# A change to a kernel

A Trainium2 kernel in Tile. Each change is traced through the code before it is run; then its result is given, and at the end why.

## The reference

~~~python
import numpy as np
import jax
import jax.numpy as jnp
def _softmax(x, axis=-1):
    return jax.nn.softmax(x, axis=axis)
def _gelu(x):
    return jax.nn.gelu(x, approximate=True)
def _silu(x):
    return jax.nn.silu(x)
def _sigmoid(x):
    return jax.nn.sigmoid(x)
def _layernorm(x, axis=-1, eps=1e-05):
    m = jnp.mean(x, axis=axis, keepdims=True)
    v = jnp.var(x, axis=axis, keepdims=True)
    return (x - m) / jnp.sqrt(v + eps)
def _scatter_add(tgt, idx, src, axis=0):
    return tgt.at[idx].add(src)
def _segment_sum(src, seg, n):
    return jax.ops.segment_sum(src, seg, n)
kernel_name = 'mk_adaln_d1_jaxref_r8_f3fc06'
def setup_inputs(seed: int=0):
    np.random.seed(seed)
    _w = jnp.asarray
    def _L0_attn_setup():
        import jax, jax.numpy as jnp
        import numpy as np
        D = 128
        M = 16
        H = D // M
        EPS = 1e-05
        def _rmsnorm(x, w, eps=EPS):
            var = jnp.mean(jnp.square(x), axis=-1, keepdims=True)
            return x * jax.lax.rsqrt(var + eps) * w
        key = jax.random.key(seed)
        ks = jax.random.split(key, 5)
        B, T = (4, 128)
        x = jax.random.normal(ks[0], (B, T, D), dtype=jnp.float32)
        norm_w = jnp.ones((D,), dtype=jnp.float32)
        s = 1.0 / np.sqrt(D)
        W_v = jax.random.uniform(ks[1], (D, D), dtype=jnp.float32, minval=-s, maxval=s)
        W_a = jax.random.uniform(ks[2], (H * M * (M + 1), D), dtype=jnp.float32, minval=-s, maxval=s)
        W_out = jax.random.uniform(ks[3], (D, D), dtype=jnp.float32, minval=-s, maxval=s)
        return {'x': x, 'norm_w': norm_w, 'W_v': W_v, 'W_a': W_a, 'W_out': W_out}
    _L0_attn_in = _L0_attn_setup()
    def _L0_ffn_setup():
        import jax, jax.numpy as jnp
        import numpy as np
        SWIGLU_ALPHA = 1.702
        SWIGLU_LIMIT = 7.0
        TOP_K = 4
        key = jax.random.key(seed)
        k = jax.random.split(key, 5)
        B, S, D, E, I = (2, 128, 128, 8, 256)
        return {'hidden_states': jax.random.normal(k[0], (B, S, D), dtype=jnp.float32), 'router_weight': jax.random.normal(k[1], (E, D), dtype=jnp.float32) * 0.02, 'router_bias': jnp.zeros((E,), dtype=jnp.float32), 'gate_up_proj': jax.random.normal(k[2], (E, 2 * I, D), dtype=jnp.float32) * 0.02, 'gate_up_proj_bias': jnp.zeros((E, 2 * I), dtype=jnp.float32), 'down_proj': jax.random.normal(k[3], (E, D, I), dtype=jnp.float32) * 0.02, 'down_proj_bias': jnp.zeros((E, D), dtype=jnp.float32)}
    _L0_ffn_in = _L0_ffn_setup()
    _L0_c = _w((lambda *s: np.random.randn(*s).astype(np.float32) * 0.05)(8, 128))
    _L0_wmod = _w((lambda *s: np.random.randn(*s).astype(np.float32) * 0.05)(128, 6 * 128) * 128 ** (-0.5))
    _d = {'L0_attn_x': _L0_attn_in['x'], 'L0_attn_norm_w': _L0_attn_in['norm_w'], 'L0_attn_W_v': _L0_attn_in['W_v'], 'L0_attn_W_a': _L0_attn_in['W_a'], 'L0_attn_W_out': _L0_attn_in['W_out'], 'L0_ffn_router_weight': _L0_ffn_in['router_weight'], 'L0_ffn_router_bias': _L0_ffn_in['router_bias'], 'L0_ffn_gate_up_proj': _L0_ffn_in['gate_up_proj'], 'L0_ffn_gate_up_proj_bias': _L0_ffn_in['gate_up_proj_bias'], 'L0_ffn_down_proj': _L0_ffn_in['down_proj'], 'L0_ffn_down_proj_bias': _L0_ffn_in['down_proj_bias'], 'L0_c': _L0_c, 'L0_wmod': _L0_wmod}
    _x0 = _d['L0_attn_x']
    _d['L0_attn_x'] = jax.random.normal(jax.random.fold_in(jax.random.key(seed), 1), (8, 512, 128), dtype=_x0.dtype)
    del _x0
    return _d
def reference(L0_attn_x, L0_attn_norm_w, L0_attn_W_v, L0_attn_W_a, L0_attn_W_out, L0_ffn_router_weight, L0_ffn_router_bias, L0_ffn_gate_up_proj, L0_ffn_gate_up_proj_bias, L0_ffn_down_proj, L0_ffn_down_proj_bias, L0_c, L0_wmod):
    def _L0_attn_ref(x, norm_w, W_v, W_a, W_out):
        import jax, jax.numpy as jnp
        import numpy as np
        D = 128
        M = 16
        H = D // M
        EPS = 1e-05
        def _rmsnorm(x, w, eps=EPS):
            var = jnp.mean(jnp.square(x), axis=-1, keepdims=True)
            return x * jax.lax.rsqrt(var + eps) * w
        B, T, _ = x.shape
        h = _rmsnorm(x, norm_w)
        v = (h @ W_v.T).reshape(B, T, H, M)
        gate_logits = (h @ W_a.T).reshape(B, T, H, M, M + 1)
        gates = jax.nn.softmax(gate_logits, axis=-1)
        a0 = gates[..., 0]
        A = gates[..., 1:]
        A_t = jnp.moveaxis(A, 1, 0)
        u_t = jnp.moveaxis(a0 * v, 1, 0)
        def step(state, inp):
            At, ut = inp
            new = jnp.einsum('bhij,bhj->bhi', At, state) + ut
            return (new, new)
        init = jnp.zeros((B, H, M), dtype=x.dtype)
        _, ys = jax.lax.scan(step, init, (A_t, u_t))
        h_out = jnp.moveaxis(ys, 0, 1).reshape(B, T, D)
        return x + h_out @ W_out.T
    def _L0_ffn_ref(hidden_states, router_weight, router_bias, gate_up_proj, gate_up_proj_bias, down_proj, down_proj_bias):
        import jax, jax.numpy as jnp
        import numpy as np
        SWIGLU_ALPHA = 1.702
        SWIGLU_LIMIT = 7.0
        TOP_K = 4
        B, S, D = hidden_states.shape
        E = router_weight.shape[0]
        x = hidden_states.reshape(-1, D)
        N = x.shape[0]
        logits = x @ router_weight.T + router_bias
        topk_logits, topk_idx = jax.lax.top_k(logits, TOP_K)
        topk_w = jax.nn.softmax(topk_logits.astype(jnp.float32), axis=-1)
        combine = jnp.zeros((N, E), dtype=jnp.float32)
        combine = combine.at[jnp.arange(N)[:, None], topk_idx].set(topk_w)
        gate_up = jnp.einsum('nd,ejd->nej', x, gate_up_proj) + gate_up_proj_bias
        gate, up = jnp.split(gate_up, 2, axis=-1)
        gate = jnp.minimum(gate, SWIGLU_LIMIT)
        up = jnp.clip(up, -SWIGLU_LIMIT, SWIGLU_LIMIT)
        act = (up + 1.0) * gate * jax.nn.sigmoid(SWIGLU_ALPHA * gate)
        out = jnp.einsum('nei,edi->ned', act, down_proj) + down_proj_bias
        y = jnp.einsum('ned,ne->nd', out, combine.astype(out.dtype))
        return y.reshape(B, S, D)
    x = L0_attn_x
    mod = (_silu(L0_c) @ L0_wmod).reshape(L0_c.shape[0], 6, 1, -1)
    sa, ca, ga, sb, cb, gb = (mod[:, 0], mod[:, 1], mod[:, 2], mod[:, 3], mod[:, 4], mod[:, 5])
    ga = (2 * (ga >= 0) - 1) * jnp.maximum(jnp.abs(ga), 0.25)
    gb = (2 * (gb >= 0) - 1) * jnp.maximum(jnp.abs(gb), 0.25)
    h = _layernorm(x, axis=-1) * (1 + ca) + sa
    x = x + ga * _L0_attn_ref(h, L0_attn_norm_w, L0_attn_W_v, L0_attn_W_a, L0_attn_W_out)
    h = _layernorm(x, axis=-1) * (1 + cb) + sb
    x = x + gb * _L0_ffn_ref(h, L0_ffn_router_weight, L0_ffn_router_bias, L0_ffn_gate_up_proj, L0_ffn_gate_up_proj_bias, L0_ffn_down_proj, L0_ffn_down_proj_bias)
    return x
_drawn_inputs = setup_inputs
def setup_inputs(seed=0):
    import zlib
    import numpy as np
    out = dict(_drawn_inputs(seed))
    spreads = {'L0_attn_norm_w': (1.0, 0.6),
     'L0_ffn_router_bias': (0.0, 0.8),
     'L0_ffn_gate_up_proj_bias': (0.0, 0.8),
     'L0_ffn_down_proj_bias': (0.0, 0.69)}
    factors = {'L0_attn_W_v': 7.575,
     'L0_attn_W_a': 8.0,
     'L0_attn_W_out': 7.306,
     'L0_ffn_router_weight': 6.153,
     'L0_ffn_gate_up_proj': 8.0,
     'L0_ffn_down_proj': 8.0}
    for name, (base, spread) in spreads.items():
        noise = np.random.default_rng([zlib.crc32(name.encode()), seed]).standard_normal(out[name].shape)
        drawn = base * np.exp(spread * noise) if base else spread * noise
        out[name] = jnp.asarray(drawn.astype(out[name].dtype))
    for name, factor in factors.items():
        out[name] = (out[name] * factor).astype(out[name].dtype)
    return out
~~~

## The kernel

This version passes the check below.

~~~python
import math
from contextlib import ExitStack
import concourse.bass as bass
import concourse.tile as tile
from concourse import mybir
from concourse.masks import make_identity
from concourse._compat import with_exitstack
F32 = mybir.dt.float32
AF = mybir.ActivationFunctionType
ALU = mybir.AluOpType
AX = mybir.AxisListType
P = 128
EPS = 1e-5
ALPHA = 1.702
LIMIT = 7.0
TOP_K = 4
SILU_MAX = ALPHA * LIMIT / (1.0 + math.exp(-ALPHA * LIMIT))
@with_exitstack
def adaln_block_kernel(
    ctx: ExitStack,
    tc: tile.TileContext,
    x: bass.AP,
    norm_w: bass.AP,
    wa_t: bass.AP,
    wv_t: bass.AP,
    wo_t: bass.AP,
    rw_t: bass.AP,
    r_bias: bass.AP,
    gu_t: bass.AP,
    gu_bias: bass.AP,
    dn_t: bass.AP,
    dn_bias: bass.AP,
    c_in: bass.AP,
    w_mod: bass.AP,
    out: bass.AP,
):
    nc = tc.nc
    B, T, D = x.shape
    H, M = 8, 16
    J = M + 1
    E = rw_t.shape[1]
    I = dn_t.shape[1]
    IC = I // P
    TQ = P // B
    NCH = T // (2 * TQ)
    CW = 2 * P
    NP = NCH * TQ
    NS = NCH // 2
    NW = 2 * CW
    GP = 2
    GW = GP * B
    NG = TQ // GP
    const = ctx.enter_context(tc.tile_pool(name="const", bufs=1))
    xs_p = ctx.enter_context(tc.tile_pool(name="xs", bufs=9))
    tok = ctx.enter_context(tc.tile_pool(name="tok", bufs=2))
    lg_p = ctx.enter_context(tc.tile_pool(name="lg", bufs=3))
    et_p = ctx.enter_context(tc.tile_pool(name="et", bufs=2))
    scan_p = ctx.enter_context(tc.tile_pool(name="scan", bufs=2))
    ffn_p = ctx.enter_context(tc.tile_pool(name="ffn", bufs=2))
    small = ctx.enter_context(tc.tile_pool(name="small", bufs=2))
    dram = ctx.enter_context(tc.tile_pool(name="dram", bufs=2, space=bass.MemoryType.DRAM))
    PS = bass.MemoryType.PSUM
    ps_s = ctx.enter_context(tc.tile_pool(name="ps_s", bufs=2, space=PS))
    ps_mm = ctx.enter_context(tc.tile_pool(name="ps_mm", bufs=2, space=PS))
    ps_gt = ctx.enter_context(tc.tile_pool(name="ps_gt", bufs=2, space=PS))
    ps_dn = ctx.enter_context(tc.tile_pool(name="ps_dn", bufs=1, space=PS))
    ps_misc = ctx.enter_context(tc.tile_pool(name="ps_misc", bufs=1, space=PS))
    def misc_psum(name):
        return ps_misc.tile([P, 512], F32, tag="misc", name=name)
    c_sb = const.tile([B, D], F32, name="c_sb")
    nc.sync.dma_start(c_sb, c_in)
    wmod_sb = ffn_p.tile([P, 6 * D], F32, tag="wB", name="wmod_sb", bufs=1)
    nc.scalar.dma_start(wmod_sb, w_mod)
    xs = {}
    def load_x(c):
        xs[c] = xs_p.tile([P, 2, D], F32, tag="x", name=f"x{c}")
        src = x.rearrange("b (c q k) d -> c k q b d", q=TQ, k=2)
        for k in range(2):
            nc.sync.dma_start(xs[c][:, k, :], src[c, k])
    load_x(0)
    load_x(1)
    nw_sb = const.tile([P, 1], F32, name="nw_sb")
    nc.sync.dma_start(nw_sb, norm_w)
    wav = const.tile([P, (J + 1) * P], F32, name="wav")
    wa_raw = lg_p.tile([P, P, J], F32, tag="L", name="wa_raw")
    nc.scalar.dma_start(wa_raw[:, : P // 2, :], wa_t[:, : P // 2 * J])
    nc.scalar.dma_start(wa_raw[:, P // 2 :, :], wa_t[:, P // 2 * J :])
    nc.scalar.dma_start(wav[:, J * P :], wv_t)
    load_x(2)
    wo_sb = const.tile([P, D], F32, name="wo_sb")
    nc.sync.dma_start(wo_sb, wo_t)
    rw_sb = const.tile([P, E], F32, name="rw_sb")
    nc.scalar.dma_start(rw_sb, rw_t)
    rb_sb = const.tile([P, E], F32, name="rb_sb")
    nc.scalar.dma_start(rb_sb, r_bias.to_broadcast([P, E]))
    gub_sb = const.tile([P, E, 2 * IC], F32, name="gub_sb")
    nc.scalar.dma_start(gub_sb, gu_bias.rearrange("p (e j) -> p e j", e=E))
    dnb_sb = const.tile([E, D], F32, name="dnb_sb")
    nc.scalar.dma_start(dnb_sb, dn_bias)
    gu_sb = const.tile([P, E, 2 * I], F32, name="gu_sb")
    nc.scalar.dma_start(gu_sb, gu_t.rearrange("p (e j) -> p e j", e=E))
    dn_sb = const.tile([P, E * IC, D], F32, name="dn_sb")
    nc.scalar.dma_start(dn_sb, dn_t.rearrange("e (ic p) d -> p (e ic) d", p=P))
    ident = const.tile([P, P], F32, name="ident")
    make_identity(nc, ident)
    same = const.tile([P, P], F32, name="same")
    nc.gpsimd.memset(same, 1.0)
    same3 = same.rearrange("p (h k) -> p h k", k=M)
    nc.gpsimd.affine_select(
        out=same3, in_=same3, compare_op=ALU.is_ge, fill=0.0, base=0,
        pattern=[[-M, H], [0, M]], channel_multiplier=1,
    )
    nc.gpsimd.affine_select(
        out=same3, in_=same3, compare_op=ALU.is_ge, fill=0.0, base=M - 1,
        pattern=[[M, H], [0, M]], channel_multiplier=-1,
    )
    head = const.tile([H, P], F32, name="head")
    nc.gpsimd.memset(head, 1.0)
    head3 = head.rearrange("p (h k) -> p h k", k=M)
    nc.gpsimd.affine_select(
        out=head3, in_=head3, compare_op=ALU.is_equal, fill=0.0, base=0,
        pattern=[[-1, H], [0, M]], channel_multiplier=1,
    )
    state0 = const.tile([P, B], F32, name="state0")
    nc.gpsimd.memset(state0, 0.0)
    mhalf = const.tile([P, 2], F32, name="mhalf")
    nc.gpsimd.memset(mhalf, -0.5)
    lower = const.tile([P, E, E], F32, name="lower")
    nc.gpsimd.memset(lower, 1.0)
    nc.gpsimd.affine_select(
        out=lower, in_=lower, compare_op=ALU.is_gt, fill=0.0, base=0,
        pattern=[[1, E], [-1, E]], channel_multiplier=0,
    )
    mod = const.tile([P, 6, D], F32, name="mod")
    def modulation():
        sil = small.tile([B, D], F32, tag="sil", name="sil", bufs=1)
        nc.scalar.activation(sil, c_sb, AF.Silu)
        psil = misc_psum("psil")
        nc.tensor.transpose(psil[:, :B], sil, ident[:B, :B])
        silT = tok.tile([P, TQ, B], F32, tag="hn", name="silT")
        nc.vector.tensor_copy(silT, psil[:, :B].unsqueeze(1).to_broadcast([P, TQ, B]))
        for half in range(2):
            pmod = misc_psum(f"pmod{half}")
            nc.tensor.matmul(
                pmod[:, : 3 * D],
                silT.rearrange("p t b -> p (t b)"),
                wmod_sb[:, half * 3 * D : (half + 1) * 3 * D],
                start=True, stop=True,
            )
            m3 = mod[:, 3 * half : 3 * half + 3, :]
            nc.scalar.copy(m3.rearrange("p a d -> p (a d)"), pmod[:, : 3 * D])
            nc.vector.tensor_scalar(m3[:, 1, :], m3[:, 1, :], 1.0, None, ALU.add)
            sgn = tok.tile([P, D], F32, tag="sgn", name=f"sgn{half}", bufs=1)
            nc.vector.tensor_scalar(sgn, m3[:, 2, :], 0.0, 2.0, ALU.is_ge, ALU.mult)
            mag = tok.tile([P, D], F32, tag="mag", name=f"mag{half}", bufs=1)
            nc.vector.scalar_tensor_tensor(mag, m3[:, 2, :], -1.0, m3[:, 2, :], ALU.mult, ALU.max)
            nc.vector.tensor_scalar(mag, mag, 0.25, None, ALU.max)
            nc.vector.scalar_tensor_tensor(m3[:, 2, :], sgn, -1.0, mag, ALU.add, ALU.mult)
    def gate_weights(i):
        cols = slice(i * P // 2, (i + 1) * P // 2)
        nc.vector.tensor_copy(
            wav[:, : J * P].rearrange("p (j c) -> p j c", c=P)[:, :, cols],
            wa_raw[:, cols, :].rearrange("p c j -> p j c"),
        )
    ub1_sb = const.tile([P, E, IC], F32, name="ub1_sb")
    gb_sb = const.tile([P, E, IC], F32, name="gb_sb")
    def biases():
        nc.vector.tensor_scalar(ub1_sb, gub_sb[:, :, IC:], 1.0, None, ALU.add)
        nc.vector.tensor_scalar(gb_sb, gub_sb[:, :, :IC], ALPHA, None, ALU.mult)
    def mod_row(i):
        return mod[:, i, :].unsqueeze(1).to_broadcast([P, 2, D])
    todo = {}
    def at(slot, fn, *args, o=5):
        todo.setdefault((slot, o), []).append((fn, args))
    def ln_stats(d, src, tag):
        d["mv"] = small.tile([P, 2, 2], F32, tag="mv" + tag, name="mv" + tag)
        for k in range(2):
            st = small.tile([P, 6], F32, tag="st" + tag, name="st" + tag)
            nc.vector.bn_stats(st, src[:, k, :])
            nc.vector.bn_aggr(d["mv"][:, k, :], st)
        rs = small.tile([P, 2], F32, tag="rs" + tag, name="rs" + tag)
        nc.gpsimd.tensor_scalar(rs, d["mv"][:, :, 1], EPS, None, ALU.add)
        nc.gpsimd.tensor_tensor(rs, rs, mhalf, ALU.pow)
        d["rs"] = rs
    def ln_apply(d, dst, src, tag):
        nm = small.tile([P, 2], F32, tag="nm" + tag, name="nm" + tag)
        nc.vector.scalar_tensor_tensor(
            nm, d["mv"][:, :, 0], -1.0, d["rs"], ALU.mult, ALU.mult
        )
        for k in range(2):
            nc.scalar.activation(
                dst[:, k, :], src[:, k, :], AF.Identity,
                bias=nm[:, k : k + 1], scale=d["rs"][:, k : k + 1],
            )
    def ln_mod(dst, scale_i, shift_i):
        nc.gpsimd.tensor_tensor(dst, dst, mod_row(scale_i), ALU.mult)
        nc.gpsimd.tensor_tensor(dst, dst, mod_row(shift_i), ALU.add)
    G = {}
    def g_ln(c):
        G[c] = g = {}
        ln_stats(g, xs[c], "a")
    def g_h(c):
        g = G[c]
        g["h"] = tok.tile([P, 2, D], F32, tag="h", name=f"h{c}")
        ln_apply(g, g["h"], xs[c], "a")
    def g_mod(c):
        ln_mod(G[c]["h"], 1, 0)
    def g_sq(c):
        g = G[c]
        ms = small.tile([P, 2], F32, tag="ms", name=f"ms{c}")
        for k in range(2):
            sq = tok.tile([P, D], F32, tag="sq", name=f"sq{c}_{k}", bufs=1)
            nc.scalar.activation(sq, g["h"][:, k, :], AF.Square, accum_out=ms[:, k : k + 1])
        rr = small.tile([P, 2], F32, tag="rr", name=f"rr{c}")
        nc.gpsimd.tensor_scalar(rr, ms, 1.0 / D, EPS, ALU.mult, ALU.add)
        nc.gpsimd.tensor_tensor(rr, rr, mhalf, ALU.pow)
        g["rr"] = rr
    def g_hn(c):
        g = G[c]
        g["hn"] = tok.tile([P, 2, D], F32, tag="hn", name=f"hn{c}")
        for k in range(2):
            nc.scalar.activation(
                g["hn"][:, k, :], g["h"][:, k, :], AF.Copy, scale=g["rr"][:, k : k + 1]
            )
    def g_tr(c):
        g = G[c]
        ph = misc_psum(f"ph{c}")
        for k in range(2):
            nc.tensor.transpose(ph[:, k * P : (k + 1) * P], g["hn"][:, k, :], ident)
        g["hnT"] = tok.tile([P, CW], F32, tag="hnT", name=f"hnT{c}")
        nc.scalar.activation(g["hnT"], ph[:, :CW], AF.Copy, scale=nw_sb)
    def g_xg(c):
        g = G[c]
        nc.gpsimd.tensor_tensor(g["h"], g["h"], mod_row(2), ALU.mult)
        nc.gpsimd.tensor_tensor(xs[c], xs[c], g["h"], ALU.add)
    def g_mm(c, b):
        g = G[c]
        if b == 0:
            g["L"] = lg_p.tile([P, J + 1, CW], F32, tag="L", name=f"L{c}")
        pg = ps_mm.tile([P, 2, CW], F32, tag="mm", name=f"pg{c}_{b}")
        for jj in range(2):
            j = 2 * b + jj
            nc.tensor.matmul(
                pg[:, jj, :], wav[:, j * P : (j + 1) * P], g["hnT"], start=True, stop=True
            )
        nc.scalar.copy(g["L"][:, 2 * b : 2 * b + 2, :], pg)
    def half(p, i=None, n=1):
        w = P // n
        return slice(p * P + (i or 0) * w, p * P + ((i or 0) + 1) * w if i is not None else (p + 1) * P)
    def g_max(c, p, i):
        g = G[c]
        if p == 0 and i == 0:
            g["mx"] = tok.tile([P, CW], F32, tag="mx", name=f"mx{c}")
        cols = half(p, i, 2)
        nc.vector.tensor_reduce(
            g["mx"][:, cols], g["L"][:, :J, cols].rearrange("p j t -> p t j"), AX.X, ALU.max
        )
    JP = [(0, 9), (9, J)]
    def g_sub(c, p, i):
        g = G[c]
        j0, j1 = JP[i]
        e = g["L"][:, j0:j1, half(p)]
        nc.gpsimd.tensor_tensor(
            e, e, g["mx"][:, half(p)].unsqueeze(1).to_broadcast([P, j1 - j0, P]), ALU.subtract
        )
    def g_exp(c, p):
        e = G[c]["L"][:, :J, half(p)]
        nc.scalar.activation(e, e, AF.Exp)
    def g_sum(c, p, i):
        g = G[c]
        if p == 0 and i == 0:
            g["z"] = tok.tile([P, CW], F32, tag="z", name=f"z{c}")
        cols = half(p, i, 2)
        nc.vector.tensor_reduce(
            g["z"][:, cols], g["L"][:, :J, cols].rearrange("p j t -> p t j"), AX.X, ALU.add
        )
    def g_rec(c, p):
        z = G[c]["z"][:, half(p)]
        nc.vector.reciprocal(z, z)
    def g_norm(c, p, i):
        g = G[c]
        j0, j1 = JP[i]
        e = g["L"][:, j0:j1, half(p)]
        nc.gpsimd.tensor_tensor(
            e, e, g["z"][:, half(p)].unsqueeze(1).to_broadcast([P, j1 - j0, P]), ALU.mult
        )
        if i == 0:
            u = g["L"][:, 0, half(p)]
            nc.gpsimd.tensor_tensor(u, u, g["L"][:, J, half(p)], ALU.mult)
    def g_et(c, i0, n):
        g = G[c]
        if i0 == 0:
            g["U"] = et_p.tile([H, M, P], F32, tag="U", name=f"U{c}")
            nc.sync.dma_start(g["U"], g["L"][:, 0, half(0)])
            g["ET"] = et_p.tile([P, M, P], F32, tag="ET", name=f"ET{c}")
        for i in range(i0, i0 + n):
            nc.sync.dma_start(g["ET"][:, i, :], g["L"][i :: M, 1:J, half(0)])
    S = {}
    SV = {}
    state = {"s": state0}
    PR = {}
    def s_u(gr):
        c, r = divmod(gr, NG)
        S[gr] = ps_s.tile([P, (M + 1) * GW], F32, tag="S", name=f"S{gr}")
        nc.tensor.matmul(
            S[gr][:, : M * GW].rearrange("p (i w) -> p i w", w=GW),
            head, G[c]["U"][:, :, r * GW : (r + 1) * GW], start=True, stop=False,
            skip_group_check=True,
        )
    def s_even(n):
        c, q = divmod(n, TQ)
        pr = scan_p.tile([P, M, B], F32, tag="pr", name=f"pr{n}", bufs=3)
        nc.vector.tensor_tensor(
            pr, G[c]["ET"][:, :, q * B : (q + 1) * B],
            state["s"].unsqueeze(1).to_broadcast([P, M, B]), ALU.mult,
        )
        sl = n % GP
        nc.tensor.matmul(
            S[n // GP][:, : M * GW].rearrange("p (i w) -> p i w", w=GW)[:, :, sl * B : (sl + 1) * B],
            same, pr, start=False, stop=True, skip_group_check=True,
        )
    def s_odd(n):
        c, q = divmod(n, TQ)
        sl = n % GP
        bank = S[n // GP]
        sm = bank[:, : M * GW].rearrange("p (i w) -> p i w", w=GW)[:, :, sl * B : (sl + 1) * B]
        ed = G[c]["L"][:, :J, P + q * B : P + (q + 1) * B]
        nc.vector.tensor_tensor(ed[:, 1:, :], ed[:, 1:, :], sm, ALU.mult)
        s2 = bank[:, M * GW + sl * B : M * GW + (sl + 1) * B]
        nc.vector.tensor_reduce(s2, ed.rearrange("p j b -> p b j"), AX.X, ALU.add)
        state["s"] = s2
    HG = NG // 2
    def s_out(gr):
        hc, r = divmod(gr, HG)
        if r == 0:
            SV[hc] = scan_p.tile([P, M + 1, HG * GW], F32, tag="SV", name=f"SV{hc}")
        nc.scalar.copy(
            SV[hc][:, :, r * GW : (r + 1) * GW],
            S.pop(gr).rearrange("p (i w) -> p i w", w=GW),
        )
    A = {}
    def a_y(c, hf):
        if hf == 0:
            A[c] = {
                "yP": scan_p.tile([P, P], F32, tag="yP", name=f"yP{c}"),
                "yD": scan_p.tile([P, P], F32, tag="yD", name=f"yD{c}"),
            }
        sv = SV.pop(2 * c + hf)
        cols = slice(hf * P // 2, (hf + 1) * P // 2)
        nc.sync.dma_start(A[c]["yP"][:, cols], sv[::M, :M, :])
        nc.gpsimd.tensor_copy(A[c]["yD"][:, cols], sv[:, M, :])
    def a_mm(c):
        a = A[c]
        a["po"] = misc_psum(f"po{c}")
        for k, y in enumerate((a["yP"], a["yD"])):
            nc.tensor.matmul(
                a["po"][:, k * P : (k + 1) * P], y, wo_sb,
                start=True, stop=True,
            )
    def a_x1(c):
        a = A[c]
        t = tok.tile([P, 2, D], F32, tag="t", name=f"t{c}", bufs=1)
        nc.vector.tensor_tensor(
            t, a["po"][:, :CW].rearrange("p (k d) -> p k d", d=D), mod_row(2), ALU.mult
        )
        nc.gpsimd.tensor_tensor(xs[c], xs[c], t, ALU.add)
    def a_ln(c):
        ln_stats(A[c], xs[c], "b")
    def a_h(c):
        A[c]["h"] = tok.tile([P, 2, D], F32, tag="h2", name=f"h2_{c}", bufs=1)
        ln_apply(A[c], A[c]["h"], xs[c], "b")
    def a_mod(c):
        ln_mod(A[c]["h"], 4, 3)
    F = {}
    def a_tr(c):
        s, r = divmod(c, 2)
        ph = misc_psum(f"ph2_{c}")
        for k in range(2):
            nc.tensor.transpose(ph[:, k * P : (k + 1) * P], A[c]["h"][:, k, :], ident)
        if r == 0:
            F[s] = {"h2T": ffn_p.tile([P, NW], F32, tag="h2T", name=f"h2T{s}")}
        nc.scalar.copy(F[s]["h2T"][:, r * CW : (r + 1) * CW], ph[:, :CW])
    KT = NW // P
    def r_lg(s):
        f = F[s]
        pr = misc_psum(f"pr{s}")
        for k in range(KT):
            nc.tensor.matmul(
                pr[:, k * E : (k + 1) * E], f["h2T"][:, k * P : (k + 1) * P], rw_sb,
                start=True, stop=True,
            )
        f["lg"] = lg = small.tile([P, KT, E], F32, tag="lg", name=f"lg{s}")
        nc.vector.tensor_tensor(
            lg, pr[:, : KT * E].rearrange("p (k e) -> p k e", e=E),
            rb_sb.unsqueeze(1).to_broadcast([P, KT, E]), ALU.add,
        )
        lmx = small.tile([P, KT], F32, tag="lmx", name=f"lmx{s}")
        nc.vector.tensor_reduce(lmx, lg, AX.X, ALU.max)
        f["le"] = le = small.tile([P, KT, E], F32, tag="le", name=f"le{s}")
        nc.vector.tensor_tensor(
            le, lg, lmx.unsqueeze(2).to_broadcast([P, KT, E]), ALU.subtract
        )
    def r_exp(s):
        le = F[s]["le"]
        nc.scalar.activation(le, le, AF.Exp)
    def r_rank(s):
        f = F[s]
        other = f["lg"].unsqueeze(2).to_broadcast([P, KT, E, E])
        mine = f["lg"].unsqueeze(3).to_broadcast([P, KT, E, E])
        gt = small.tile([P, KT, E, E], F32, tag="gt", name=f"gt{s}", bufs=1)
        nc.vector.tensor_tensor(gt, other, mine, ALU.is_gt)
        eq = small.tile([P, KT, E, E], F32, tag="eq", name=f"eq{s}", bufs=1)
        nc.vector.tensor_tensor(eq, other, mine, ALU.is_equal)
        eqf = eq.rearrange("p k e f -> p k (e f)")
        nc.gpsimd.tensor_tensor(
            eqf, eqf,
            lower.rearrange("p e f -> p (e f)").unsqueeze(1).to_broadcast([P, KT, E * E]),
            ALU.mult,
        )
        nc.gpsimd.tensor_tensor(gt, gt, eq, ALU.add)
        f["gt"] = gt
    def r_comb(s):
        f = F[s]
        rank = small.tile([P, KT, E], F32, tag="rank", name=f"rank{s}")
        nc.vector.tensor_reduce(rank, f["gt"], AX.X, ALU.add)
        comb = small.tile([P, KT, E], F32, tag="comb", name=f"comb{s}")
        nc.vector.scalar_tensor_tensor(comb, rank, float(TOP_K), f["le"], ALU.is_lt, ALU.mult)
        cs = small.tile([P, KT], F32, tag="cs", name=f"cs{s}")
        nc.vector.tensor_reduce(cs, comb, AX.X, ALU.add)
        nc.vector.reciprocal(cs, cs)
        nc.vector.tensor_tensor(
            comb, comb, cs.unsqueeze(2).to_broadcast([P, KT, E]), ALU.mult
        )
        f["comb"] = comb
    def r_bc(s):
        f = F[s]
        pc = misc_psum(f"pc{s}")
        for k in range(KT):
            nc.tensor.transpose(pc[:E, k * P : (k + 1) * P], f["comb"][:, k, :], ident)
        f["cT"] = small.tile([E, NW], F32, tag="cT", name=f"cT{s}")
        nc.scalar.copy(f["cT"], pc[:E, :])
        cA = ffn_p.tile([P, NW], F32, tag="w", name=f"cA{s}")
        nc.scalar.mul(cA[:E, :], pc[:E, :], 1.0 / ALPHA)
        f["cD"] = dram.tile([E, NW], F32, tag="cD", name=f"cD{s}")
        nc.sync.dma_start(f["cD"], cA[:E, :])
    def r_wb(s, e0, n):
        f = F[s]
        if e0 == 0:
            f["wB"] = ffn_p.tile([P, E, NW], F32, tag="wB", name=f"wB{s}", bufs=1)
        src = f["cD"][e0 : e0 + n].rearrange("e n -> (e n)").unsqueeze(0)
        nc.sync.dma_start(f["wB"][:, e0 : e0 + n, :], src.to_broadcast([P, n * NW]))
    def e_front(s, u):
        e, ic = divmod(u, IC)
        f = F[s]
        pup = ps_mm.tile([P, NW], F32, tag="mm", name=f"pup{s}_{u}")
        nc.tensor.matmul(
            pup, gu_sb[:, e, I + ic * P : I + (ic + 1) * P], f["h2T"], start=True, stop=True
        )
        up = ffn_p.tile([P, NW], F32, tag="up", name=f"up{s}_{u}", bufs=5)
        nc.scalar.activation(up, pup, AF.Identity, bias=ub1_sb[:, e, ic : ic + 1])
        nc.gpsimd.tensor_scalar(up, up, 1.0 + LIMIT, 1.0 - LIMIT, ALU.min, ALU.max)
        f["up", u] = up
    def e_gate(s, u):
        e, ic = divmod(u, IC)
        f = F[s]
        pgt = ps_gt.tile([P, NW], F32, tag="gt", name=f"pgt{s}_{u}")
        nc.tensor.matmul(
            pgt, gu_sb[:, e, ic * P : (ic + 1) * P], f["h2T"], start=True, stop=True
        )
        nc.scalar.activation(pgt, pgt, AF.Silu, bias=gb_sb[:, e, ic : ic + 1], scale=ALPHA)
        f["gt", u] = pgt
    def e_act(s, u):
        f = F[s]
        up = f["up", u]
        nc.vector.scalar_tensor_tensor(up, f.pop(("gt", u)), SILU_MAX, up, ALU.min, ALU.mult)
    def e_down(s, e):
        f = F[s]
        pd = ps_dn.tile([P, NW], F32, tag="pd", name=f"pd{s}_{e}")
        for ic in range(IC):
            nc.tensor.matmul(
                pd, dn_sb[:, e * IC + ic, :], f.pop(("up", e * IC + ic)),
                start=(ic == 0), stop=(ic == IC - 1),
            )
        f["pd", e] = pd
    def e_comb(s, e):
        f = F[s]
        pd = f.pop(("pd", e))
        if e == 0:
            f["yT"] = ffn_p.tile([P, NW], F32, tag="yT", name=f"yT{s}")
            nc.vector.tensor_tensor(f["yT"], pd, f["wB"][:, e, :], ALU.mult)
            return
        w = ffn_p.tile([P, NW], F32, tag="w", name=f"w{s}_{e}")
        nc.vector.tensor_tensor(w, pd, f["wB"][:, e, :], ALU.mult)
        nc.gpsimd.tensor_tensor(f["yT"], f["yT"], w, ALU.add)
    def e_out(s, r):
        f = F[s]
        c = 2 * s + r
        pb = misc_psum(f"pb{c}")
        for k in range(2):
            blk = slice((2 * r + k) * P, (2 * r + k + 1) * P)
            o = pb[:, k * P : (k + 1) * P]
            nc.tensor.matmul(o, f["yT"][:, blk], ident, start=True, stop=False)
            nc.tensor.matmul(o, f["cT"][:, blk], dnb_sb, start=False, stop=True)
        t = tok.tile([P, 2, D], F32, tag="y", name=f"y{c}", bufs=1)
        nc.vector.tensor_tensor(
            t, pb[:, :CW].rearrange("p (k d) -> p k d", d=D), mod_row(5), ALU.mult
        )
        nc.gpsimd.tensor_tensor(t, t, xs[c], ALU.add)
        dst = out.rearrange("b (c q k) d -> c k q b d", q=TQ, k=2)
        for k in range(2):
            nc.sync.dma_start(dst[c, k], t[:, k, :])
    for n in range(-1, NP):
        if n >= 0:
            at(n, s_odd, n, o=0)
        if n + 1 < NP:
            at(n, s_even, n + 1, o=1)
    for gr in range(NP // GP):
        at(gr * GP - 2, s_u, gr, o=0 if gr == 0 else 2)
        at(gr * GP + GP, s_out, gr, o=2)
    at(-60, modulation)
    at(-39, gate_weights, 0)
    at(-39, gate_weights, 1)
    at(-30, biases)
    for c in range(NCH):
        s0 = c * TQ
        if c >= 3:
            at(s0 - 48, load_x, c)
        at(s0 - 44, g_ln, c)
        at(s0 - 43, g_h, c)
        at(s0 - 42, g_mod, c)
        at(s0 - 41, g_sq, c)
        at(s0 - 40, g_hn, c)
        at(s0 - 39, g_tr, c)
        at(s0 - 38, g_xg, c)
        for b in range((J + 1) // 2):
            at(s0 - 32 + b * 12 // 9, g_mm, c, b)
        for p in range(2):
            for i in range(2):
                at(s0 - 20 + 2 * p + i, g_max, c, p, i)
                at(s0 - 18 + 2 * p + i, g_sub, c, p, i)
                at(s0 - 14 + 3 * p + i, g_sum, c, p, i)
                at(s0 - 11 + 3 * p + i, g_norm, c, p, i)
            at(s0 - 15, g_exp, c, p)
            at(s0 - 12 + 3 * p, g_rec, c, p)
        for r in range(4):
            at(s0 - 9 + r, g_et, c, 4 * r, 4)
        e0 = s0 + TQ
        at(s0 + TQ // 2 + 1, a_y, c, 0, o=3)
        at(e0 + 1, a_y, c, 1, o=3)
        at(e0 + 3, a_mm, c)
        at(e0 + 3, a_x1, c)
        at(e0 + 4, a_ln, c)
        at(e0 + 5, a_h, c)
        at(e0 + 5, a_mod, c)
        at(e0 + 6, a_tr, c)
    for s in range(NS):
        e0 = (2 * s + 2) * TQ
        at(e0 + 7, r_lg, s)
        at(e0 + 8, r_exp, s)
        at(e0 + 8, r_rank, s)
        at(e0 + 9, r_comb, s)
        at(e0 + 10, r_bc, s)
        for k in range(4):
            at(e0 + 11 + k, r_wb, s, 2 * k, 2)
        for u in range(E * IC):
            at(e0 + 7 + 2 * u, e_front, s, u)
            at(e0 + 8 + 2 * u, e_gate, s, u)
            at(e0 + 9 + 2 * u, e_act, s, u)
        for e in range(E):
            at(e0 + 12 + 4 * e, e_down, s, e)
            at(e0 + 14 + 4 * e, e_comb, s, e)
        at(e0 + 44, e_out, s, 0)
        at(e0 + 45, e_out, s, 1)
    with tc.manual_schedule():
        for key in sorted(todo):
            for fn, args in todo[key]:
                fn(*args)
def kernel(**inputs):
    import numpy as np
    import concourse.bacc as bacc
    from concourse.bass_utils import run_bass_kernel_spmd
    a = {n: np.asarray(v) for n, v in inputs.items()}
    E, I2, D = a["L0_ffn_gate_up_proj"].shape
    laid = {
        "x": a["L0_attn_x"],
        "norm_w": a["L0_attn_norm_w"].reshape(D, 1),
        "wa_t": a["L0_attn_W_a"].T,
        "wv_t": a["L0_attn_W_v"].T,
        "wo_t": a["L0_attn_W_out"].T,
        "rw_t": a["L0_ffn_router_weight"].T,
        "r_bias": a["L0_ffn_router_bias"].reshape(1, E),
        "gu_t": a["L0_ffn_gate_up_proj"].transpose(2, 0, 1).reshape(D, E * I2),
        "gu_bias": a["L0_ffn_gate_up_proj_bias"].reshape(E * I2 // 128, 128).T,
        "dn_t": a["L0_ffn_down_proj"].transpose(0, 2, 1),
        "dn_bias": a["L0_ffn_down_proj_bias"],
        "c": a["L0_c"],
        "w_mod": a["L0_wmod"],
    }
    nc = bacc.Bacc("TRN2", target_bir_lowering=False, num_devices=1)
    arrays, args = {}, []
    for name, v in laid.items():
        v = np.ascontiguousarray(v)
        arrays[f"in_{name}_dram"] = v
        args.append(
            nc.dram_tensor(f"in_{name}_dram", v.shape, mybir.dt.from_np(v.dtype), kind="ExternalInput").ap()
        )
    args.append(
        nc.dram_tensor("out_0_dram", laid["x"].shape, F32, kind="ExternalOutput").ap()
    )
    with tile.TileContext(nc) as tc:
        adaln_block_kernel(tc, *args)
    r = run_bass_kernel_spmd(nc, [arrays], core_ids=[0])
    return r.results[0]["out_0_dram"]
~~~

## The check

Each version is built for the chip and then run in the instruction-level simulator with its race detector on. The run must end, and the outputs must be finite and agree with the reference within bounds. A version can fail by a data race, a semaphore race, a deadlock, NaN or inf, wrong values, a read of memory that it has not written, or a refusal by the build. The simulator fills memory that was never written with NaN and refuses most reads of bytes that still belong to an earlier tile. Tile gives a tile its slot at its first write; tiles of one tag take their slots in the order in which the code first writes them, while other ready work may be reordered; a deadlock over slots is found when the kernel is built.

## Change 1, to the kernel above

~~~diff
--- before.py
+++ after.py
@@ -314,10 +314,12 @@
             pr, G[c]["ET"][:, :, q * B : (q + 1) * B],
             state["s"].unsqueeze(1).to_broadcast([P, M, B]), ALU.mult,
         )
+        PR[n] = pr
+    def s_sum(n):
         sl = n % GP
         nc.tensor.matmul(
             S[n // GP][:, : M * GW].rearrange("p (i w) -> p i w", w=GW)[:, :, sl * B : (sl + 1) * B],
-            same, pr, start=False, stop=True, skip_group_check=True,
+            same, PR.pop(n), start=False, stop=True, skip_group_check=True,
         )
     def s_odd(n):
         c, q = divmod(n, TQ)
@@ -514,6 +516,7 @@
             at(n, s_odd, n, o=0)
         if n + 1 < NP:
             at(n, s_even, n + 1, o=1)
+            at(n, s_sum, n + 1, o=9)
     for gr in range(NP // GP):
         at(gr * GP - 2, s_u, gr, o=0 if gr == 0 else 2)
         at(gr * GP + GP, s_out, gr, o=2)
@@ -536,14 +539,14 @@
             at(s0 - 32 + b * 12 // 9, g_mm, c, b)
         for p in range(2):
             for i in range(2):
-                at(s0 - 20 + 2 * p + i, g_max, c, p, i)
-                at(s0 - 18 + 2 * p + i, g_sub, c, p, i)
-                at(s0 - 14 + 3 * p + i, g_sum, c, p, i)
-                at(s0 - 11 + 3 * p + i, g_norm, c, p, i)
-            at(s0 - 15, g_exp, c, p)
-            at(s0 - 12 + 3 * p, g_rec, c, p)
+                at(s0 - 21 + 4 * p + 2 * i, g_max, c, p, i)
+                at(s0 - 18 + 4 * p + i, g_sub, c, p, i)
+                at(s0 - 12 + 4 * p + 2 * i, g_sum, c, p, i)
+                at(s0 - 8 + 4 * p + i, g_norm, c, p, i)
+            at(s0 - 13, g_exp, c, p)
+            at(s0 - 9 + 4 * p, g_rec, c, p)
         for r in range(4):
-            at(s0 - 9 + r, g_et, c, 4 * r, 4)
+            at(s0 - 7 + r, g_et, c, 4 * r, 4)
         e0 = s0 + TQ
         at(s0 + TQ // 2 + 1, a_y, c, 0, o=3)
         at(e0 + 1, a_y, c, 1, o=3)
~~~

### Trace

1. The hunks in order.
 - `s_even` keeps the vector multiply and stores `PR[n] = pr`. New `s_sum(n)` holds the accumulating matmul into `S[n // GP]`. Touched: tag "pr" (bufs=3), the PSUM tag "S" (bufs=2), dict `PR`.
 - `at(n, s_sum, n + 1, o=9)` puts that matmul at the end of slot n.
 - The softmax steps `g_max`, `g_sub`, `g_sum`, `g_norm`, `g_exp`, `g_rec` get new slots. Touched: tags "L" (3), "mx" (2), "z" (2).
 - `g_et` moves from `s0 - 9 + r` to `s0 - 7 + r`. Touched: tags "U" and "ET" (2 each).

2. Constants: B=8, T=512, so TQ=16, NCH=16, NP=256, GP=2, GW=16, NG=8, HG=4. Emission is `for key in sorted(todo)` with keys `(slot, o)`, then append order within a key. Both key parts are integers and no key holds a function, so sorting stays legal.

3. Names. `PR = {}` already stands beside `state`, before these functions. `s_even` no longer computes `sl`, and none of its remaining lines uses it. `s_sum` computes its own `sl` and uses `S`, `same`, `PR`. The matmul's operands and shapes are the old ones: `same` [128,128], `pr` [128,16,8], an output of 16 by 8 fp32 columns in PSUM. No new operand form arises.

4. Is each `PR` entry written before its pop? First trip n=-1: slot -1 has `s_even(0)` at o=1 and `s_sum(0)` at o=9. Middle, n=20: `s_even(21)` at (20,1), `s_sum(21)` at (20,9). Last, n=254: `s_even(255)`, `s_sum(255)`. At n=255 the guard `n + 1 < NP` drops both. One store meets one pop throughout, and the store is first.

5. Does the sum land before `s_odd` reads it? `s_odd(n)` is at (n,0) and `s_sum(n)` at (n-1,9). The earlier key is emitted first, so the read of `sm` follows the matmul in program order, and Tile makes the RAW wait from the access history of `bank`.

6. Does the late matmul cross the group opening or closing? `s_u(gr)` is at (2gr-2, 2), or (-2,0) for gr=0. `s_sum(2gr)` is at (2gr-1, 9) and `s_sum(2gr+1)` at (2gr, 9). So `start=True` comes first, its 256 columns have their written-bits set, and both sums add onto `u`. No other matmul with `start=True` targets that tile between them. As the Trainium skill's PSUM page has it, a matmul without the first flag adds where the bit is set, and vector writes such as `s2` do not alter bits. `s2` lies at columns 256 to 271, outside the matmul's output.
 `s_out(gr)` is at (2gr+2, 2), after `s_odd(2gr+1)` at (2gr+1, 0). The `S.pop(gr)` therefore cannot precede a lookup: `s_sum(2gr+1)` looked up `S[gr]` two slots earlier.

7. PSUM slot recycling, bufs=2. `S(gr)` is first written at (2gr-2,2) and needs `S(gr-2)` free. Its last accesses are `s_even(2gr-2)` at (2gr-3,1), reading `s2`, and `s_out(gr-2)` at (2gr-2,2). Both `s_out(gr-2)` and `s_u(gr)` share a key; the `gr` loop appends the former two iterations earlier, so it precedes. `s_sum` of gr-2 ended at slot 2gr-4. The new o=9 lengthens no lifetime past that.

8. Same-bank contact: in slot 2gr, `s_odd(2gr)` reads and writes the bank, `s_even(2gr+1)` reads `s2`, then `s_sum(2gr+1)` writes it from the tensor engine. Tile's bank-level dependencies serialize two engines in one tensor's bank, so no collision follows.

9. Could the moved matmul deadlock the tensor queue? It now sits behind the o=5 matmuls of slot n. Those depend on items with earlier keys or earlier positions in their list; none depends on `s_sum(n+1)`, which has the last o. Every slot release checked here precedes its reuse in emission order, so in-order queues have no cycle. Tag "pr": tile n+3 is first written at (n+2,1), tile n freed at (n-1,9).

10. Softmax slots relative to s0.
 - `g_mm` b=8: -32 + 96//9 = -22.
 - `g_max`: (0,0) -21, (0,1) -19, (1,0) -17, (1,1) -15.
 - `g_sub`: p=0 at -18, -17; p=1 at -14, -13.
 - `g_exp`: both at -13.
 - `g_sum`: -12, -10, -8, -6.
 - `g_rec`: -9, -5.
 - `g_norm`: p=0 at -8, -7; p=1 at -4, -3.
 The last logits precede the first max. Each half's subtraction starts after both its maxima: -19 before -18, -15 before -14. Sums at -12,-10 precede the -9 reciprocal; -8,-6 precede -5.

11. Tie at -13: does exp of half 1 run before `g_sub(1,1)`? Append order is `g_exp(c,0)` at the end of p=0, then `g_sub(c,1,1)` inside p=1, then `g_exp(c,1)`. The tie resolves correctly. `g_exp(c,0)` covers only columns `half(0)`, finished at -17.

12. Tie at -7: `g_norm(0,1)` against `g_et` r=0, which copies all of `1:J`. The norm is appended in the p loop, and the `g_et` loop stands after it, so normalization is emitted first. `U` reads row 0, multiplied by row J in `g_norm(0,0)` at -8. The p=1 norms at -4, -3 touch columns 128 to 255, while the copies read 0 to 127.

13. Consumers. `g_et` ends at -4 with all 16 rows of `ET`. `s_u(8c)` reads `U` at -2 and `s_even(16c)` reads `ET` at -1: written first, with DMA completion handled by Tile's semaphores. `s_odd(16c)` at 0 reads half 1, normalized by -3. For c=0 the same negative slots apply.

14. Tile lifetimes. `mx`: -21 to -13; `z`: -12 to -3; period 16 with two slots, free in time. `U`/`ET` of c+2 are first written at s0+25, after chunk c's last `s_even` at s0+14. `L(c+3)` is first written at s0+16; the last read of `L(c)` is `s_odd` at s0+15. First writes stay in chunk order and sizes do not change.

15. Weighing: no line shows a read ahead of its writer, a lost sum or a slot reused early. The riskiest new access is the `g_et` copy at -7 in the same slot as the last half-0 normalization; append order plus Tile's RAW dependency closes it. Second is `s_sum` at o=9, closed by `s_odd` lying in the next slot. The forecast is that the version passes.

Verdict before the run: it passes the check (chance of passing: 95 in 100).

### Result

The version passed the check.

## Why change 1 passed

A near version produced NaN or inf:

~~~text
NonfiniteError: stb_1686 has 76 nonfinite elements, 9.895833333333332%
~~~

From that version to this one:

~~~diff
--- before.py
+++ after.py
@@ -540,12 +540,12 @@
         for p in range(2):
             for i in range(2):
-                at(s0 - 20 + 4 * p + 2 * i, g_max, c, p, i)
-                at(s0 - 17 + 4 * p + i, g_sub, c, p, i)
-                at(s0 - 11 + 4 * p + 2 * i, g_sum, c, p, i)
+                at(s0 - 21 + 4 * p + 2 * i, g_max, c, p, i)
+                at(s0 - 18 + 4 * p + i, g_sub, c, p, i)
+                at(s0 - 12 + 4 * p + 2 * i, g_sum, c, p, i)
                 at(s0 - 8 + 4 * p + i, g_norm, c, p, i)
-            at(s0 - 12, g_exp, c, p)
-            at(s0 - 8 + 4 * p, g_rec, c, p)
+            at(s0 - 13, g_exp, c, p)
+            at(s0 - 9 + 4 * p, g_rec, c, p)
         for r in range(4):
-            at(s0 - 6 + r, g_et, c, 4 * r, 4)
+            at(s0 - 7 + r, g_et, c, 4 * r, 4)
         e0 = s0 + TQ
         at(s0 + TQ // 2 + 1, a_y, c, 0, o=3)
~~~

The easiest break is order inside one slot. `at` appends to a list, and the `p` loop appends `g_norm` in its inner `i` loop, before `g_rec`. If both share a slot, the multiply is emitted first and program order makes it read the raw sum, so Tile's dependencies preserve the wrong order. That rule comes from the code.

Here `at(s0 - 9 + 4 * p, g_rec, c, p)` gives -9 and -5, while `g_norm` runs at -8, -7 and -4, -3. The sums end at -10 and -6, so each reciprocal lies between its sum and its first multiply.

The near version's `at(s0 - 8 + 4 * p, g_rec, c, p)` gave -8 and -4, tied with `g_norm(c, p, 0)`. Rows 0 to 8 of each half were multiplied by `z` instead of 1/`z`; rows 9 to 16, one slot later, came out right. Gates that should sum to one became too large, and the recurrence most likely grew until the statistics after attention overflowed.

The message fits: `stb` is `"st" + tag` for tag "b", the statistics tile of `a_ln` after attention. It has 128 × 6 = 768 elements, and 76/768 is 9.8958 %.

On a chip. No chip run of this version is shown, and a pass in the simulator leaves that open.

The trace in hindsight. The forecast was right. Step 10 holds the deciding numbers: `g_rec` "-9, -5" and `g_norm` "p=0 at -8, -7; p=1 at -4, -3". Its closing sentences compare sums with reciprocals, and never say that each reciprocal precedes its multiply; that follows only from its list. Steps 11 and 12 tested append order for the ties at -13 and -7, which is the mechanism that broke the near version at -8 and -4. The pass agrees with steps 4 to 9 on the delayed `s_sum` and with step 14 on the slots.

To carry over. When a change moves stages in a slot table, check every producer and consumer pair for a shared slot, and where they tie, read the append order, because Tile faithfully orders whatever program order results.
